# A change to a kernel

A Trainium2 kernel in raw Bass. Each change is traced through the code before it is run; then its result is given, and at the end why.

## The inputs

From the reference program:

~~~python
kernel_name = 'mk_cond_resid_d2_seqx_r2_a05498'
_drawn_inputs = setup_inputs
def setup_inputs(seed: int=0):
    np.random.seed(seed)
    _w = jnp.asarray
    def _rec_inputs():
        import jax
        import jax.numpy as jnp
        _rk = jax.random.key(seed)
        x = -0.000125 + 0.9999 * jax.random.normal(jax.random.fold_in(_rk, 1), (32, 128, 512), jnp.float32)
        _lenS = 128 - jax.random.randint(jax.random.fold_in(_rk, 7), (32,), 0, max(1, 128 // 4) + 1, jnp.int32)
        _lenS2 = 128 - jax.random.randint(jax.random.fold_in(_rk, 8), (32,), 0, max(1, 128 // 4) + 1, jnp.int32)
        cond_1024 = -0.00493535 + 1.00056 * jax.random.normal(jax.random.fold_in(_rk, 11), (32, 512), jnp.float32)
        return (x, cond_1024)
    x, cond_1024 = _rec_inputs()
    def _L0_cond_setup():
        import jax, jax.numpy as jnp
        import numpy as np
        N, T, D, H = (64, 256, 512, 512)
        key = jax.random.key(seed)
        k1, k2, k3, k4 = jax.random.split(key, 4)
        x = jax.random.normal(k1, (N, T, D), dtype=jnp.float32)
        h0 = jax.random.normal(k2, (N, H), dtype=jnp.float32)
        Wx = jax.random.normal(k3, (D, H), dtype=jnp.float32) / np.sqrt(D)
        Wh = jax.random.normal(k4, (H, H), dtype=jnp.float32) / np.sqrt(H)
        b = jnp.zeros((H,), dtype=jnp.float32)
        return {'x': x, 'h0': h0, 'Wx': Wx, 'Wh': Wh, 'b': b}
    _L0_cond_all = _L0_cond_setup()
    _L0_cond_in = {k: v for k, v in _L0_cond_all.items() if k in ('Wx', 'Wh', 'b')}
    del _L0_cond_all
    def _L1_cond_setup():
        import jax, jax.numpy as jnp
        import numpy as np
        import math
        N, T, D, H = (64, 256, 512, 512)
        key = jax.random.key(seed)
        k1, k2, k3, k4 = jax.random.split(key, 4)
        x = jax.random.normal(k1, (N, T, D), dtype=jnp.float32)
        h0 = jax.random.normal(k2, (N, H), dtype=jnp.float32)
        Wx = jax.random.normal(k3, (D, 4 * H), dtype=jnp.float32) / math.sqrt(D)
        Wh = jax.random.normal(k4, (H, 4 * H), dtype=jnp.float32) / math.sqrt(H)
        b = jnp.zeros((4 * H,), dtype=jnp.float32)
        return {'x': x, 'h0': h0, 'Wx': Wx, 'Wh': Wh, 'b': b}
    _L1_cond_all = _L1_cond_setup()
    _L1_cond_in = {k: v for k, v in _L1_cond_all.items() if k in ('Wx', 'Wh', 'b')}
    del _L1_cond_all
    return {'x': x, 'cond_1024': cond_1024, 'L0_cond_Wx': _L0_cond_in['Wx'], 'L0_cond_Wh': _L0_cond_in['Wh'], 'L0_cond_b': _L0_cond_in['b'], 'L1_cond_Wx': _L1_cond_in['Wx'], 'L1_cond_Wh': _L1_cond_in['Wh'], 'L1_cond_b': _L1_cond_in['b']}
def setup_inputs(seed=0):
    import zlib
    import numpy as np
    out = dict(_drawn_inputs(seed))
    spreads = {'L0_cond_b': (0.0, 0.1), 'L1_cond_b': (0.0, 0.295)}
    factors = {}
    for name, (base, spread) in spreads.items():
        noise = np.random.default_rng([zlib.crc32(name.encode()), seed]).standard_normal(out[name].shape)
        drawn = base * np.exp(spread * noise) if base else spread * noise
        out[name] = jnp.asarray(drawn.astype(out[name].dtype))
    for name, factor in factors.items():
        out[name] = (out[name] * factor).astype(out[name].dtype)
    return out
~~~

## The kernel

This version passes the check below. Parts that the changes do not touch are left out, as marked.

~~~python
from contextlib import ExitStack
import concourse.bass as bass
from concourse import mybir
ALU = mybir.AluOpType
ACT = mybir.ActivationFunctionType
F32 = mybir.dt.float32
F32R = mybir.dt.float32r
F16 = mybir.dt.float16
I32 = mybir.dt.int32
P = 128
TG = 4
DMA = 16
LAG = 6
NX = 8
S0 = 8
G0 = S0 // TG
R0 = 24
RG = R0 // TG
def rnn_lstm_kernel(nc, x, h0, WxR, WhR, bR, WxL, WhL, bL, out):
    B, T, D = x.shape
    H = WhR.shape[0]
    J = H // P
    G = WhL.shape[1] // H
    GH = G * H
    GU = G * P
    NG = T // TG
    assert D == H and B * J == P and TG * B == P and J == TG and GU == 512 and B == 32
    ctx = ExitStack()
    with ctx:
        def sb(name, shape, dt=F32):
            return ctx.enter_context(nc.sbuf_tensor(name, shape, dt))
        def bank(name):
            return ctx.enter_context(nc.psum_tensor(name, [P, 512], F32))
        def sem(name):
            return ctx.enter_context(nc.semaphore(name))
# ... lines 36 to 69 left out
        hT_lo = sb("hT_lo", [P, J, B], F16)
        peaks = sb("peaks", [P, 10 + NG])
        peak_col = sb("peak_col", [P, 1])
        peak_diag = sb("peak_diag", [P, 8])
        ident = sb("ident", [P, P])
        ones = sb("ones", [P, P])
        w_peak = sb("w_peak", [P, 2])
        w_power = sb("w_power", [P, 2])
        w_inverse = sb("w_inverse", [P, 2])
        w_scale = sb("w_scale", [P, 2])
        w_unit = sb("w_unit", [P, 1])
        g_bound = sb("g_bound", [P, NG])
        g_power = sb("g_power", [P, NG])
        unscale = sb("unscale", [P, NG])
        g_inverse = sb("g_inverse", [P, 2, NG])
        g_scale = sb("g_scale", [P, 2, NG])
        r_peak = sb("r_peak", [P, 2])
        r_power = sb("r_power", [P, 2])
        r_inverse = sb("r_inverse", [P, 2])
        r_scale = sb("r_scale", [P, 2])
        r_unit = sb("r_unit", [P, 1])
        unscale_r = sb("unscale_r", [P, NG])
        g_inverse_r = sb("g_inverse_r", [P, 2, NG])
        g_scale_r = sb("g_scale_r", [P, 2, NG])
        OF_H, OF_X = 0, 1
        X_PEAK = 8
        R_PEAK = 8 + NG
        wxr_again = wxl_raw[0]
        halves_r = [[whl_raw[of][:, :].bitcast(F16)[:, part * GH:(part + 1) * GH] for part in (0, 1)] for of in (0, 1)]
        xT_late = wxl_raw[1][:, 0:J * TG * B].rearrange("p (k t b) -> p k t b", k=J, t=TG)
        hT_r_hi, hT_r_lo = [wxl_raw[2][:, i * P:(i + 1) * P].bitcast(F16)[:, 0:J * B].rearrange("p (k b) -> p k b", k=J)
                            for i in (0, 1)]
        x16 = [[wxl_raw[3][:, (2 * part + i) * 2 * P:(2 * part + i + 1) * 2 * P].bitcast(F16).rearrange("p (k m) -> p k m", k=J)
# ... lines 103 to 128 left out
        w_step = [sem("whl_scale_step"), sem("wxl_scale_step")]
# ... lines 130 to 135 left out
        scale_step = sem("scale_step")
# ... lines 137 to 145 left out
        r_step = sem("rnn_weight_scale_step")
        r_scale_step = sem("rnn_scale_step")
# ... lines 148 to 175 left out
        FIRST, END = -9, T + LAG
        WXR_AT = -6
        MAX_AT = {0: [0], 1: [1], 2: [2], 3: [3], 5: [4], 6: [5, 6], 7: [7]}
        SCALE_AT = {OF_H: 4, OF_X: 8}
        W_HIGH_AT = {4: [(OF_H, 0)], 5: [(OF_H, 1)], 6: [(OF_H, 2)], 7: [(OF_H, 3)],
                     9: [(OF_X, 0), (OF_X, 1)], 10: [(OF_X, 2)], 11: [(OF_X, 3)]}
        W_LOW_AT = {5: [(OF_H, 0)], 8: [(OF_H, 1), (OF_H, 2)], 9: [(OF_H, 3)],
                    10: [(OF_X, 0), (OF_X, 1)], 11: [(OF_X, 2)], 12: [(OF_X, 3)]}
        HALVES_AT = {1: (1, 0), 2: (1, 1), 3: (2, 0), 4: (2, 1)}
        W_STEPS = 5
        X_STEPS = 6
        R_STEPS = 5
        RX_STEPS = 4
        BATCHES = [(G0, 2)] + [(g, 4) for g in range(4, NG, 4)]
        BATCH_AT = [10, 17] + [TG * g - 4 for g, _ in BATCHES[2:]]
        R_SCALE_AT = 18
        R_PEAK_AT = {13: OF_H, 16: OF_X}
        R_HIGH_AT = {20: OF_H, 21: OF_X}
        R_LOW_AT = {21: OF_H, 22: OF_X}
        PEAK_AT = {-5: 0, 1: 1, 3: 2, 7: 3, 11: 4, 13: 5, 14: 6, 15: 7, 18: 8}
        PEAK_AT.update({4 * g - 17: g for g in range(9, NG)})
        EXCHANGE = {OF_H: 0, OF_X: 1}
        EXCHANGE_R = 4
        def exchange_x(i):
            return i + 2 if i < 2 else i + 3
        def batch_of(g):
            return 0 if g < 4 else g // 4
        raw = [whl_raw, wxl_raw]
        split = [whl, wxl]
        def wait(eng, s, value):
            if value > 0:
                eng.wait_ge(s, value)
        def group(step):
            return step // TG, step % TG
        def sliced_dram(t, first):
            v = t.rearrange("b t (j u) -> j b t u", j=J)
            return [v[j, :, first:first + TG, :] for j in range(J)]
        def chunk_rows(w, k):
            return w.rearrange("(p k) n -> k p n", k=J)[k]
        def by_chunk(v):
            return v.rearrange("p (l k) -> p k l", k=J)
        def quarter(j):
            return slice(j * B, (j + 1) * B)
        def xT_of(g):
            return xT_late if g >= RG and g % 2 == 1 else xT
        def weights_free(eng):
            eng.wait_ge(xl_mm, S0)
            eng.wait_ge(w_split[OF_X], J)
        def x_loaded(eng, g):
            eng.wait_ge(x_in[g % NX], DMA * J * (g // NX + 1))
        block = ctx.enter_context(nc.Block())
        def load_x(eng, g):
            for j, src in enumerate(sliced_dram(x, g * TG)):
                eng.dma_start(xb[g % NX][quarter(j), :, :], src).then_inc(x_in[g % NX], DMA)
        @block.sync
        def _(sp):
            def load_chunk(dst, w, k, loaded):
                sp.dma_start(dst, chunk_rows(w, k)).then_inc(loaded, DMA)
# ... lines 234 to 257 left out
            for g in range(NG):
# ... lines 259 to 264 left out
                if g + NX < NG:
                    sp.wait_ge(stored, DMA * J * (g + 1))
                    load_x(sp, g + NX)
            sp.wait_ge(stored, DMA * J * NG)
        @block.gpsimd
        def _(pool):
# ... lines 271 to 275 left out
            def add_out(s):
                g, t = group(s)
                pool.wait_ge(lstm_h, s + 1)
                nc.gpsimd.tensor_tensor(xb[g % NX][:, t, :], xb[g % NX][:, t, :], h_l[s % 2][:, :], ALU.add).then_inc(out_done, 1)
            def add_y(r):
                g, t = group(r)
                if t == 0:
                    x_loaded(pool, g)
                    pool.wait_ge(x_turned, g + 1)
                    pool.wait_ge(x_peaked, g + 1)
                pool.wait_ge(rnn_h, r + 1)
                nc.gpsimd.tensor_tensor(xb[g % NX][:, t, :], xb[g % NX][:, t, :], h_r[r % 2][:, :], ALU.add).then_inc(y_done, 1)
            def add_bias(r):
                g, t = group(r)
                if r == 0:
                    pool.wait_ge(s_bias_r, DMA)
                pool.wait_ge(xr_out, r + 1)
                nc.gpsimd.tensor_tensor(xr[g % 2][:, t, :], xr[g % 2][:, t, :], bias_r[:, :], ALU.add).then_inc(xr_done, 1)
            def add_bias_r16(r):
                pool.wait_ge(r16_out, r - R0 + 1)
                nc.gpsimd.tensor_tensor(xr[r % 2][:, 0, :], xr[r % 2][:, 0, :], bias_r[:, :], ALU.add).then_inc(r16_sum, 1)
            def add_yT(r):
                g, t = group(r)
                if t == 0:
                    pool.wait_ge(x_turned, g + 1)
                    wait(pool, y_split, g - 1 - G0)
                pool.wait_ge(rnn_hT, r + 2)
                nc.gpsimd.tensor_tensor(yT[g % 2][:, :, t, :], xT_of(g)[:, :, t, :], hT_r[:, :, :], ALU.add).then_inc(yT_done, 1)
# ... lines 304 to 314 left out
        def _(act):
            def split_wxr(k):
                act.wait_ge(s_wxr[k], DMA)
                nc.scalar.activation(wxr_hi[:, k, :], wxr_raw[:, k * H:(k + 1) * H], ACT.Copy).then_inc(wxr_high, 1)
            def x_hi(g):
                act.wait_ge(x_turned, g + 1)
                wait(act, xr_mm, g - 1)
                nc.scalar.activation(xT_hi[g % 2][:, :, :].rearrange("p k m -> p (k m)"),
                                     xT_of(g)[:, :, :, :].rearrange("p k t b -> p (k t b)"), ACT.Copy).then_inc(x_high, 1)
            def x16_hi(g):
                act.wait_ge(x_turned, g + 1)
                act.wait_ge(r_scale_step, RX_STEPS * batch_of(g))
                if g == RG:
                    weights_free(act)
                wait(act, x16_mm, TG * (g - 1) - R0)
                nc.scalar.activation(x16[0][g % 2], xT_of(g)[:, :, :, :].rearrange("p k t b -> p k (t b)"), ACT.Copy,
                                     scale=g_scale_r[:, OF_X, g:g + 1]).then_inc(x16_high, 1)
            def y_hi(g):
                if g < RG:
                    act.wait_ge(y_turned, g + 1)
                else:
                    act.wait_ge(yT_done, TG * (g + 1) - R0)
                act.wait_ge(scale_step, X_STEPS * (batch_of(g) + 1))
                wait(act, xl_mm, TG * (g - 1))
                nc.scalar.activation(yT_hi[g % 2][:, :, :, :].rearrange("p k t b -> p (k t b)"),
                                     yT[g % 2][:, :, :, :].rearrange("p k t b -> p (k t b)"), ACT.Copy,
                                     scale=g_scale[:, OF_X, g:g + 1]).then_inc(y_high, 1)
            def row_out(r):
                g, t = group(r)
                act.wait_ge(xr_mm, g + 1)
                wait(act, rnn_pre, r - 2 * TG + 1)
                for j in range(J):
                    done = nc.scalar.activation(xr[g % 2][quarter(j), t, :], ps_xr[g % 2][quarter(t), j * P:(j + 1) * P], ACT.Copy)
                done.then_inc(xr_out, 1)
            def weight_high(of, k):
                act.wait_ge(w_step[of], W_STEPS)
                nc.scalar.activation(split[of][0][k][:, :], raw[of][k][:, :], ACT.Copy,
                                     scale=w_scale[:, of:of + 1]).then_inc(w_high[of], 1)
            def rnn_weight_high(of):
                act.wait_ge(r_step, R_STEPS)
                act.wait_ge(lstm_mm, S0)
                act.wait_ge(w_split[OF_H], J)
                src = wxr_again[:, :] if of == OF_X else whr[:, :, :].rearrange("p k n -> p (k n)")
                nc.scalar.activation(halves_r[of][0], src, ACT.Copy, scale=r_scale[:, of:of + 1]).then_inc(r_high, 1)
            def other_half_out(r):
                g, t = group(r)
                act.wait_ge(rnn_mm, r + 1)
                act.wait_ge(rnn_pre, r - 1)
                nc.scalar.activation(xr[r % 2][0:64, 0, :], ps_r16[r % 2][64:128, 0:P], ACT.Copy, scale=unscale_r[64:128, g:g + 1])
                nc.scalar.activation(xr[r % 2][64:128, 0, :], ps_r16[r % 2][0:64, P:2 * P], ACT.Copy,
                                     scale=unscale_r[0:64, g:g + 1]).then_inc(r16_out, 1)
            def rnn_h_hi(r):
                g = (r + 1) // TG
                act.wait_ge(rnn_hT, r + 2)
                act.wait_ge(rnn_mm, r + 1)
                if r == R0 - 1:
                    weights_free(act)
                act.wait_ge(r_scale_step, RX_STEPS * batch_of(g))
                nc.scalar.activation(hT_r_hi[:, :, :], hT_r[:, :, :], ACT.Copy, scale=g_scale_r[:, OF_H, g:g + 1]).then_inc(rnn_hi, 1)
            def gate_values(s):
                act.wait_ge(lstm_pre, 2 * s + 1)
                nc.scalar.activation(gates[:, 0:2 * P], pre_l[:, 0:2 * P], ACT.Sigmoid).then_inc(lstm_act, 1)
                act.wait_ge(lstm_pre, 2 * s + 2)
                nc.scalar.activation(gates[:, 3 * P:GU], pre_l[:, 3 * P:GU], ACT.Tanh).then_inc(lstm_act, 1)
                nc.scalar.activation(gates[:, 2 * P:3 * P], pre_l[:, 2 * P:3 * P], ACT.Sigmoid).then_inc(lstm_act, 1)
            def cell_tanh(s):
                act.wait_ge(lstm_c, s + 1)
                nc.scalar.activation(tanh_c[:, :], c[:, :], ACT.Tanh).then_inc(lstm_act, 1)
            def rnn_tanh(r):
                act.wait_ge(rnn_pre, r + 1)
                wait(act, y_done, r - 1)
                nc.scalar.activation(h_r[r % 2][:, :], pre_r[:, :], ACT.Tanh).then_inc(rnn_h, 1)
            for k in range(FIRST, END):
# ... lines 388 to 391 left out
                if R0 <= k < T:
                    other_half_out(k)
                if t == 2 and RG <= n + 1 < NG:
                    x16_hi(n + 1)
                if k >= R0 and t == 0 and G0 <= n - 1 < NG:
# ... lines 397 to 417 left out
        def _(dve):
            nc.vector.memset(c[:, :], 0.0).then_inc(c_zero, 1)
            def start_state():
                dve.wait_ge(s_h0, DMA)
                nc.vector.transpose(hT_r[:, :, :], by_chunk(h0n[:, :])).then_inc(rnn_hT, 1)
                nc.vector.transpose(h0T[:, :].rearrange("p (k b) -> p k b", k=J), by_chunk(h0n[:, :])).then_inc(h0_turned, 1)
            def split_wxr(k):
                dve.wait_ge(wxr_high, k + 1)
                nc.vector.tensor_tensor(wxr_lo[:, k, :], wxr_raw[:, k * H:(k + 1) * H], wxr_hi[:, k, :].bitcast(F32),
                                        ALU.subtract).then_inc(wxr_split, 1)
            def turn_x(g):
                x_loaded(dve, g)
                wait(dve, x_split, min(g, RG))
                wait(dve, x16_split, g - 1 - RG)
                wait(dve, yT_done, TG * (g - 1) - R0)
                if g == RG + 1:
                    weights_free(dve)
                nc.vector.transpose(xT_of(g)[:, :, :, :].rearrange("p k t b -> p t k b"),
                                    xb[g % NX][:, :, :].rearrange("p t (l k) -> p t k l", k=J)).then_inc(x_turned, 1)
            def x_lo(g):
                dve.wait_ge(x_high, g + 1)
                nc.vector.tensor_tensor(xT_lo[g % 2][:, :, :].rearrange("p k m -> p (k m)"),
                                        xT_of(g)[:, :, :, :].rearrange("p k t b -> p (k t b)"),
                                        xT_hi[g % 2][:, :, :].rearrange("p k m -> p (k m)").bitcast(F32),
                                        ALU.subtract).then_inc(x_split, 1)
            def x16_lo(g):
                dve.wait_ge(x16_high, g - RG + 1)
                nc.vector.scalar_tensor_tensor(out=x16[1][g % 2], in0=xT_of(g)[:, :, :, :].rearrange("p k t b -> p k (t b)"),
                                               scalar=g_scale_r[:, OF_X, g:g + 1], in1=x16[0][g % 2],
                                               op0=ALU.mult, op1=ALU.subtract).then_inc(x16_split, 1)
            def peak_of_x(g):
                x_loaded(dve, g)
                nc.vector.tensor_reduce(peaks[:, X_PEAK + g:X_PEAK + g + 1], xb[g % NX][:, :, :].rearrange("p t u -> p (t u)"),
                                        mybir.AxisListType.X, ALU.max, apply_absolute_value=True).then_inc(x_peaked, 1)
            def turn_y(g):
                dve.wait_ge(y_done, TG * (g + 1))
                wait(dve, xl_mm, min(TG * (g - 1), S0))
                wait(dve, y_split, g - 1 - G0)
                nc.vector.transpose(yT[g % 2][:, :, :, :].rearrange("p k t b -> p t k b"),
                                    xb[g % NX][:, :, :].rearrange("p t (l k) -> p t k l", k=J)).then_inc(y_turned, 1)
            def y_lo(g):
                dve.wait_ge(y_high, g - G0 + 1)
                nc.vector.scalar_tensor_tensor(out=yT_lo[g % 2][:, :, :, :].rearrange("p k t b -> p (k t b)"),
                                               in0=yT[g % 2][:, :, :, :].rearrange("p k t b -> p (k t b)"),
                                               scalar=g_scale[:, OF_X, g:g + 1],
                                               in1=yT_hi[g % 2][:, :, :, :].rearrange("p k t b -> p (k t b)"),
                                               op0=ALU.mult, op1=ALU.subtract).then_inc(y_split, 1)
            def spread(exchange, n):
                dve.wait_ge(peaks_T, exchange + 1)
                nc.vector.tensor_reduce(peak_col[0:n, :], ps_pk[0:n, 0:P], mybir.AxisListType.X, ALU.max).then_inc(peaks_col, 1)
                dve.wait_ge(peaks_col, exchange + 1)
                if exchange == 0:
                    dve.wait_ge(ident_done, 1)
                nc.vector.tensor_scalar(peak_diag[0:n, 0:n], ident[0:n, 0:n], peak_col[0:n, :], None, ALU.mult).then_inc(peaks_diag, 1)
            def weight_scale(of):
                col, done = slice(of, of + 1), w_step[of]
                dve.wait_ge(peaks_all, EXCHANGE[of] + 1)
                nc.vector.tensor_reduce(w_peak[:, col], ps_pk[:, P:P + J], mybir.AxisListType.X, ALU.max).then_inc(done, 1)
                dve.wait_ge(done, 1)
                nc.vector.tensor_scalar(w_peak[:, col], w_peak[:, col], 2.0 ** -60, None, ALU.max).then_inc(done, 1)
                dve.wait_ge(done, 2)
                nc.vector.tensor_scalar(w_power[:, col].bitcast(I32), w_peak[:, col].bitcast(I32), 0x7F800000, None,
                                        ALU.bitwise_and).then_inc(done, 1)
                dve.wait_ge(done, 3)
                nc.vector.tensor_scalar(w_inverse[:, col], w_power[:, col], 2.0 ** -14, None, ALU.mult).then_inc(done, 1)
                dve.wait_ge(done, 4)
                nc.vector.reciprocal(w_scale[:, col], w_inverse[:, col]).then_inc(done, 1)
                dve.wait_ge(done, 5)
                if of == OF_X:
                    dve.wait_ge(w_step[OF_H], W_STEPS)
                    nc.vector.tensor_scalar(w_unit[:, :], w_inverse[:, 0:1], w_inverse[:, 1:2], 2.0 ** -14, ALU.max,
                                            ALU.mult).then_inc(done, 1)
                    dve.wait_ge(done, W_STEPS + 1)
            def rnn_weight_scale():
                dve.wait_ge(peaks_all, EXCHANGE_R + 1)
                nc.vector.tensor_scalar(r_peak[:, :], ps_pk[:, P:P + 2], 2.0 ** -60, None, ALU.max).then_inc(r_step, 1)
                dve.wait_ge(r_step, 1)
                nc.vector.tensor_scalar(r_power[:, :].bitcast(I32), r_peak[:, :].bitcast(I32), 0x7F800000, None,
                                        ALU.bitwise_and).then_inc(r_step, 1)
                dve.wait_ge(r_step, 2)
                nc.vector.tensor_scalar(r_inverse[:, :], r_power[:, :], 2.0 ** -14, None, ALU.mult).then_inc(r_step, 1)
                dve.wait_ge(r_step, 3)
                nc.vector.reciprocal(r_scale[:, :], r_inverse[:, :]).then_inc(r_step, 1)
                nc.vector.tensor_scalar(r_unit[:, :], r_inverse[:, 0:1], r_inverse[:, 1:2], 2.0 ** -14, ALU.max,
                                        ALU.mult).then_inc(r_step, 1)
                dve.wait_ge(r_step, 5)
            def x_scale(i):
                (first, count), done = BATCHES[i], scale_step
                cols = slice(first, first + count)
                dve.wait_ge(peaks_all, exchange_x(i) + 1)
                nc.vector.tensor_scalar(g_bound[:, cols], ps_pk[:, P:P + count], 1.0, None, ALU.add).then_inc(done, 1)
                dve.wait_ge(done, X_STEPS * i + 1)
                nc.vector.tensor_scalar(g_power[:, cols].bitcast(I32), g_bound[:, cols].bitcast(I32), 0x7F800000, None,
                                        ALU.bitwise_and).then_inc(done, 1)
                dve.wait_ge(done, X_STEPS * i + 2)
                nc.vector.tensor_scalar(unscale[:, cols], g_power[:, cols], w_unit[:, :], None, ALU.mult).then_inc(done, 1)
                dve.wait_ge(done, X_STEPS * i + 3)
                nc.vector.tensor_scalar(g_inverse[:, 0, cols], unscale[:, cols], w_scale[:, 0:1], None, ALU.mult).then_inc(done, 1)
                nc.vector.tensor_scalar(g_inverse[:, 1, cols], unscale[:, cols], w_scale[:, 1:2], None, ALU.mult).then_inc(done, 1)
                dve.wait_ge(done, X_STEPS * i + 5)
                nc.vector.reciprocal(g_scale[:, :, cols], g_inverse[:, :, cols]).then_inc(done, 1)
            def x_scale_r(i):
                (first, count), done = BATCHES[i], r_scale_step
                cols, before = slice(first, first + count), RX_STEPS * (i - 1)
                dve.wait_ge(r_step, R_STEPS)
                dve.wait_ge(scale_step, X_STEPS * i + 2)
                nc.vector.tensor_scalar(unscale_r[:, cols], g_power[:, cols], r_unit[:, :], None, ALU.mult).then_inc(done, 1)
                dve.wait_ge(done, before + 1)
                nc.vector.tensor_scalar(g_inverse_r[:, 0, cols], unscale_r[:, cols], r_scale[:, 0:1], None, ALU.mult).then_inc(done, 1)
                nc.vector.tensor_scalar(g_inverse_r[:, 1, cols], unscale_r[:, cols], r_scale[:, 1:2], None, ALU.mult).then_inc(done, 1)
                dve.wait_ge(done, before + 3)
                nc.vector.reciprocal(g_scale_r[:, :, cols], g_inverse_r[:, :, cols]).then_inc(done, 1)
            def rnn_weight_peak(of):
                if of == OF_X:
                    dve.wait_ge(s_wxr_again, DMA)
                src = wxr_again[:, :] if of == OF_X else whr[:, :, :].rearrange("p k n -> p (k n)")
                nc.vector.tensor_reduce(peaks[:, R_PEAK + of:R_PEAK + of + 1], src, mybir.AxisListType.X, ALU.max,
                                        apply_absolute_value=True).then_inc(r_peaked, 1)
            def rnn_weight_low(of):
                dve.wait_ge(r_high, of + 1)
                src = wxr_again[:, :] if of == OF_X else whr[:, :, :].rearrange("p k n -> p (k n)")
                nc.vector.scalar_tensor_tensor(out=halves_r[of][1], in0=src, scalar=r_scale[:, of:of + 1], in1=halves_r[of][0],
                                               op0=ALU.mult, op1=ALU.subtract).then_inc(r_split, 1)
            def weight_low(of, k):
                dve.wait_ge(w_high[of], k + 1)
                nc.vector.scalar_tensor_tensor(out=split[of][1][k][:, :], in0=raw[of][k][:, :], scalar=w_scale[:, of:of + 1],
                                               in1=split[of][0][k][:, :], op0=ALU.mult, op1=ALU.subtract).then_inc(w_split[of], 1)
            def weight_peak(i):
                of, k = i // J, i % J
                dve.wait_ge((s_whl, s_wxl)[of][k], DMA)
                nc.vector.tensor_reduce(peaks[:, i:i + 1], raw[of][k][:, :], mybir.AxisListType.X, ALU.max,
                                        apply_absolute_value=True).then_inc(w_peaked, 1)
            def cell(s):
# ... lines 551 to 554 left out
                for half in (0, 1):
                    cols = slice(half * 2 * P, (half + 1) * 2 * P)
                    nc.vector.scalar_tensor_tensor(out=pre_l[:, cols], in0=ps_l[s % 2][:, cols],
                                                   scalar=1.0 if s < S0 else unscale[:, g:g + 1],
                                                   in1=bias_l[:, cols], op0=ALU.mult, op1=ALU.add).then_inc(lstm_pre, 1)
                dve.wait_ge(lstm_act, 4 * s + 1)
                if s == 0:
                    dve.wait_ge(c_zero, 1)
                wait(dve, lstm_c, s)
                nc.vector.tensor_tensor(fc[:, :], gates[:, P:2 * P], c[:, :], ALU.mult).then_inc(lstm_fc, 1)
                dve.wait_ge(lstm_act, 4 * s + 2)
                nc.vector.tensor_tensor(ig[:, :], gates[:, 0:P], gates[:, 3 * P:GU], ALU.mult).then_inc(lstm_fc, 1)
                dve.wait_ge(lstm_fc, 2 * s + 2)
                nc.vector.tensor_tensor(c[:, :], fc[:, :], ig[:, :], ALU.add).then_inc(lstm_c, 1)
            def hidden(s):
                n = s + 2 - S0
                dve.wait_ge(lstm_act, 4 * s + 4)
                if 0 < n and s + 1 < T:
                    g = (s + 1) // TG
                    factor = g_scale[:, OF_H, g:g + 1]
                    if n == 1:
                        dve.wait_ge(scale_step, X_STEPS)
                    wait(dve, lstm_hT_hi, n - 1)
                    nc.vector.scalar_tensor_tensor(out=h_hi[:, :], in0=gates[:, 2 * P:3 * P], scalar=factor, in1=tanh_c[:, :],
                                                   op0=ALU.mult, op1=ALU.mult).then_inc(lstm_hi, 1)
                    dve.wait_ge(lstm_hi, n)
                    nc.vector.transpose(hT_hi[:, :, :], by_chunk(h_hi[:, :])).then_inc(lstm_hT_hi, 1)
                wait(dve, out_done, s - 1)
                nc.vector.tensor_tensor(h_l[s % 2][:, :], gates[:, 2 * P:3 * P], tanh_c[:, :], ALU.mult).then_inc(lstm_h, 1)
                dve.wait_ge(lstm_h, s + 1)
                if n <= 0:
                    nc.vector.transpose(hT_l[:, :, :], by_chunk(h_l[s % 2][:, :])).then_inc(lstm_hT, 1)
                elif s + 1 < T:
                    wait(dve, lstm_hT_lo, n - 1)
                    nc.vector.scalar_tensor_tensor(out=h_lo[:, :], in0=h_l[s % 2][:, :], scalar=factor, in1=h_hi[:, :],
                                                   op0=ALU.mult, op1=ALU.subtract).then_inc(lstm_lo, 1)
                    dve.wait_ge(lstm_lo, n)
                    nc.vector.transpose(hT_lo[:, :, :], by_chunk(h_lo[:, :])).then_inc(lstm_hT_lo, 1)
            def rnn_add(r):
                g, t = group(r)
                dve.wait_ge(xr_done, r + 1)
                dve.wait_ge(rnn_mm, r + 1)
                nc.vector.tensor_tensor(pre_r[:, :], ps_r[:, 0:P], xr[g % 2][:, t, :], ALU.add).then_inc(rnn_pre, 1)
            def rnn_add_r16(r):
                g, t = group(r)
                dve.wait_ge(r16_sum, r - R0 + 1)
                for m in (0, 1):
                    half = slice(64 * m, 64 * (m + 1))
                    last = nc.vector.scalar_tensor_tensor(out=pre_r[half, :], in0=ps_r16[r % 2][half, m * P:(m + 1) * P],
                                                          scalar=unscale_r[half, g:g + 1], in1=xr[r % 2][half, 0, :],
                                                          op0=ALU.mult, op1=ALU.add)
                last.then_inc(rnn_pre, 1)
            def rnn_h_lo(r):
                g, n = (r + 1) // TG, r + 2 - R0
                dve.wait_ge(rnn_hi, n)
                nc.vector.scalar_tensor_tensor(out=hT_r_lo[:, :, :].rearrange("p k b -> p (k b)"),
                                               in0=hT_r[:, :, :].rearrange("p k b -> p (k b)"),
                                               scalar=g_scale_r[:, OF_H, g:g + 1],
                                               in1=hT_r_hi[:, :, :].rearrange("p k b -> p (k b)"),
                                               op0=ALU.mult, op1=ALU.subtract).then_inc(rnn_lo, 1)
            def rnn_turn(r):
                dve.wait_ge(rnn_h, r + 1)
                wait(dve, yT_done, r - R0)
                nc.vector.transpose(hT_r[:, :, :], by_chunk(h_r[r % 2][:, :])).then_inc(rnn_hT, 1)
            for k in range(FIRST, END):
                n, t = k // TG, k % TG
                if 0 <= k - LAG < T:
                    cell(k - LAG)
                if 0 <= k < R0:
                    rnn_add(k)
                if R0 <= k < T:
                    rnn_h_lo(k - 1)
                if 0 <= k - LAG < T:
                    hidden(k - LAG)
                if 0 <= k < R0:
                    rnn_turn(k)
                if R0 <= k < T:
                    rnn_add_r16(k)
                if t == 0 and G0 <= n - 1 < NG:
                    y_lo(n - 1)
                if t == 1 and 0 <= n + 2 < RG and n + 2 != 1:
                    turn_x(n + 2)
                if t == 1 and RG <= n + 1 < NG:
                    turn_x(n + 1)
                if t == 2 and 0 <= n + 2 < RG and n + 2 != 1:
                    x_lo(n + 2)
                if t == 2 and RG <= n + 1 < NG:
                    x16_lo(n + 1)
                if t == 3 and 0 <= n < RG:
# ... lines 644 to 647 left out
                    rnn_turn(k)
                for of, at in SCALE_AT.items():
                    if k == at:
                        spread(EXCHANGE[of], J)
                for of, chunk in W_LOW_AT.get(k, []):
                    weight_low(of, chunk)
                for of, at in SCALE_AT.items():
                    if k == at:
                        weight_scale(of)
                if k - 1 in BATCH_AT:
                    x_scale(BATCH_AT.index(k - 1))
                if k - 1 == R_SCALE_AT:
                    rnn_weight_scale()
                    x_scale_r(1)
                if k - 1 in BATCH_AT[2:]:
                    x_scale_r(BATCH_AT.index(k - 1))
                if k in BATCH_AT:
                    spread(exchange_x(BATCH_AT.index(k)), BATCHES[BATCH_AT.index(k)][1])
                if k == R_SCALE_AT:
                    spread(EXCHANGE_R, 2)
                if k in R_PEAK_AT:
                    rnn_weight_peak(R_PEAK_AT[k])
                if k in R_LOW_AT:
                    rnn_weight_low(R_LOW_AT[k])
                if k == 0:
                    turn_x(1)
                for i in MAX_AT.get(k, []):
# ... lines 675 to 682 left out
        def _(pe):
            def gate_slice(w, j):
                return w[:, :].rearrange("p (g j u) -> p j g u", j=J, u=P)[:, j, :, :]
# ... lines 686 to 710 left out
            def recurrent_r(r):
                if r == 0:
                    pe.wait_ge(s_whr, DMA * J)
                pe.wait_ge(rnn_hT, r + 1)
                for k in range(J):
                    for j in range(J):
                        last = nc.tensor.matmul(ps_r[quarter(j), 0:P], hT_r[:, k, :], whr[:, k, j * P:(j + 1) * P],
                                                start=(k == 0), stop=(k == J - 1))
                last.then_inc(rnn_mm, 1)
            def product_l(s):
                g, t = group(s)
                wait(pe, lstm_pre, 2 * (s - 1))
                if s < S0:
                    if t == 0:
                        pe.wait_ge(y_turned, g + 1)
                    for k in range(J):
                        if s == 0:
                            pe.wait_ge(s_wxl[k], DMA)
                            pe.wait_ge(s_whl[k], DMA)
                        for j in range(J):
                            last = nc.tensor.matmul(ps_l[s % 2][quarter(j), :], yT[g % 2][:, k, t, :], gate_slice(wxl_raw[k], j),
                                                    start=(k == 0), stop=False)
                    last.then_inc(xl_mm, 1)
                    return
                if s == S0:
                    pe.wait_ge(w_split[OF_X], J)
                if t == 0:
                    pe.wait_ge(y_split, g - G0 + 1)
                for y_part, w_part in ((0, 0), (0, 1), (1, 0)):
                    for k in range(J):
                        for j in range(J):
                            last = nc.tensor.matmul(ps_l[s % 2][quarter(j), :], (yT_hi, yT_lo)[y_part][g % 2][:, k, t, :],
                                                    gate_slice(wxl[w_part][k], j), start=(y_part == w_part == 0 and k == 0),
                                                    stop=False)
                last.then_inc(xl_mm, 1)
            def product_r(g, first, last):
                if first == 0:
                    pe.wait_ge(x_split, g + 1)
                    wait(pe, xr_out, TG * (g - 1))
                ps = ps_xr[g % 2][:, :]
                for k in range(first, last):
# ... lines 752 to 759 left out
            def quadrant_of_r16(w, chunk, c):
                return w[:, chunk * H:(chunk + 1) * H].rearrange("p (m c u) -> p c m u", m=2, c=2)[:, c, :, :]
            def recurrent_r16(r):
                pe.wait_ge(rnn_hi, r + 1 - R0)
                for h_part, w_part in ((0, 0), (0, 1), (1, 0)):
                    if h_part == 1:
                        pe.wait_ge(rnn_lo, r + 1 - R0)
                    for k in (0, 1):
                        for p in (0, 1):
                            for c in (0, 1):
                                last = nc.tensor.matmul(ps_r16[r % 2][quarter(2 * p + c), 0:2 * P],
                                                        (hT_r_hi, hT_r_lo)[h_part][:, 2 * p + k, :],
                                                        quadrant_of_r16(halves_r[OF_H][w_part], 2 * p + k, c), start=False,
                                                        stop=(h_part == 1 and k == 1))
                last.then_inc(rnn_mm, 1)
            def product_r16(r):
                g, t = group(r)
                if r == R0:
                    pe.wait_ge(r_split, 2)
                if t == 0:
                    pe.wait_ge(x16_split, g - RG + 1)
                pe.wait_ge(rnn_pre, r - 1)
                for x_part, w_part in ((0, 0), (0, 1), (1, 0)):
                    for k in (0, 1):
                        for p in (0, 1):
                            for c in (0, 1):
                                last = nc.tensor.matmul(ps_r16[r % 2][quarter(2 * p + c), 0:2 * P],
                                                        x16[x_part][g % 2][:, 2 * p + k, t * B:(t + 1) * B],
                                                        quadrant_of_r16(halves_r[OF_X][w_part], 2 * p + k, c),
                                                        start=(x_part == w_part == 0 and k == 0), stop=False)
                last.then_inc(x16_mm, 1)
            def turn_peaks(exchange, cols):
                if exchange == 0:
                    pe.wait_ge(ident_done, 1)
                nc.tensor.matmul(ps_pk[0:cols.stop - cols.start, 0:P], peaks[:, cols], ident[:, :], start=True,
                                 stop=True).then_inc(peaks_T, 1)
            def spread_peaks(exchange, n):
                if exchange == 0:
                    pe.wait_ge(ones_done, 1)
                pe.wait_ge(peaks_diag, exchange + 1)
                nc.tensor.matmul(ps_pk[:, P:P + n], ones[0:n, :], peak_diag[0:n, 0:n], start=True, stop=True).then_inc(peaks_all, 1)
            for k in range(FIRST, END):
                n, t = k // TG, k % TG
                if 0 <= k - LAG < T:
                    recurrent_l(k - LAG)
                if 0 <= k < R0:
                    recurrent_r(k)
                for of, at in SCALE_AT.items():
                    if k == at:
                        pe.wait_ge(w_peaked, J * (of + 1))
                        if of == OF_X:
                            pe.wait_ge(w_step[OF_H], 1)
                        turn_peaks(EXCHANGE[of], slice(J * of, J * (of + 1)))
                if k - 1 in BATCH_AT:
                    i = BATCH_AT.index(k - 1)
                    spread_peaks(exchange_x(i), BATCHES[i][1])
                if k - 1 == R_SCALE_AT:
                    spread_peaks(EXCHANGE_R, 2)
                if k in BATCH_AT:
                    i = BATCH_AT.index(k)
                    first, count = BATCHES[i]
                    pe.wait_ge(x_peaked, first + count)
                    pe.wait_ge(w_step[OF_X], 1)
                    wait(pe, scale_step, X_STEPS * i)
                    if i == 2:
                        pe.wait_ge(r_step, 1)
                    turn_peaks(exchange_x(i), slice(X_PEAK + first, X_PEAK + first + count))
                if k == R_SCALE_AT:
                    pe.wait_ge(r_peaked, 2)
                    pe.wait_ge(scale_step, X_STEPS + 1)
                    turn_peaks(EXCHANGE_R, slice(R_PEAK, R_PEAK + 2))
                if 0 <= k - LAG + 1 < T:
                    product_l(k - LAG + 1)
                for of, at in SCALE_AT.items():
                    if k == at:
                        spread_peaks(EXCHANGE[of], J)
                if t == 0 and 0 <= n + 1 < RG and n + 1 not in (1, 2):
                    product_r(n + 1, 0, J)
                if k in HALVES_AT:
                    g, half = HALVES_AT[k]
                    product_r(g, half * J // 2, (half + 1) * J // 2)
                if R0 <= k < T:
                    recurrent_r16(k)
                if R0 <= k + 1 < T:
                    product_r16(k + 1)
_INS = ["x", "cond_1024", "L0_cond_Wx", "L0_cond_Wh", "L0_cond_b", "L1_cond_Wx", "L1_cond_Wh", "L1_cond_b"]
def kernel(**inputs):
    import numpy as np
    import concourse.bacc as bacc
    from concourse.bass_utils import run_bass_kernel_spmd
    nc = bacc.Bacc("TRN2", target_bir_lowering=False, num_devices=1)
    arrays, args = {}, []
    for name in _INS:
        a = np.ascontiguousarray(inputs[name])
        arrays[f"in_{name}"] = a
        args.append(nc.dram_tensor(f"in_{name}", a.shape, mybir.dt.from_np(a.dtype), kind="ExternalInput").ap())
    shape = inputs["x"].shape
    out = nc.dram_tensor("out_0", shape, F32, kind="ExternalOutput").ap()
    rnn_lstm_kernel(nc, *args, out)
    r = run_bass_kernel_spmd(nc, [arrays], core_ids=[0])
    return r.results[0]["out_0"]
~~~

## The check

Each version is built for the chip and then run in the instruction-level simulator with its race detector on. The run must end, and the outputs must be finite and agree with the reference within bounds. A version can fail by a data race, a semaphore race, a deadlock, NaN or inf, wrong values, a read of memory that it has not written, or a refusal by the build. The simulator fills memory that was never written with NaN and refuses most reads of bytes that still belong to an earlier tile.

## Change 1, to the kernel above

~~~diff
--- before.py
+++ after.py
@@ -77,20 +77,17 @@
         w_power = sb("w_power", [P, 2])
         w_inverse = sb("w_inverse", [P, 2])
         w_scale = sb("w_scale", [P, 2])
-        w_unit = sb("w_unit", [P, 1])
         g_bound = sb("g_bound", [P, NG])
         g_power = sb("g_power", [P, NG])
-        unscale = sb("unscale", [P, NG])
-        g_inverse = sb("g_inverse", [P, 2, NG])
-        g_scale = sb("g_scale", [P, 2, NG])
+        factors = sb("factors", [P, 6])
+        g_products = sb("g_products", [P, 6, NG])
+        g_inverses = sb("g_inverses", [P, 6, NG])
         r_peak = sb("r_peak", [P, 2])
         r_power = sb("r_power", [P, 2])
         r_inverse = sb("r_inverse", [P, 2])
         r_scale = sb("r_scale", [P, 2])
-        r_unit = sb("r_unit", [P, 1])
-        unscale_r = sb("unscale_r", [P, NG])
-        g_inverse_r = sb("g_inverse_r", [P, 2, NG])
-        g_scale_r = sb("g_scale_r", [P, 2, NG])
+        unscale, unscale_r = g_products[:, 0, :], g_products[:, 3, :]
+        g_scale, g_scale_r = g_inverses[:, 1:3, :], g_inverses[:, 4:6, :]
         OF_H, OF_X = 0, 1
         X_PEAK = 8
         R_PEAK = 8 + NG
@@ -183,11 +180,11 @@
                     10: [(OF_X, 0), (OF_X, 1)], 11: [(OF_X, 2)], 12: [(OF_X, 3)]}
         HALVES_AT = {1: (1, 0), 2: (1, 1), 3: (2, 0), 4: (2, 1)}
         W_STEPS = 5
-        X_STEPS = 6
-        R_STEPS = 5
-        RX_STEPS = 4
+        X_STEPS = 4
+        R_STEPS = 6
+        RX_STEPS = 2
         BATCHES = [(G0, 2)] + [(g, 4) for g in range(4, NG, 4)]
-        BATCH_AT = [10, 17] + [TG * g - 4 for g, _ in BATCHES[2:]]
+        BATCH_AT = [10, 17] + [TG * g - 5 for g, _ in BATCHES[2:]]
         R_SCALE_AT = 18
         R_PEAK_AT = {13: OF_H, 16: OF_X}
         R_HIGH_AT = {20: OF_H, 21: OF_X}
@@ -198,6 +195,11 @@
         EXCHANGE_R = 4
         def exchange_x(i):
             return i + 2 if i < 2 else i + 3
+        def rnn_scales(eng, g):
+            if batch_of(g) == 1:
+                eng.wait_ge(r_scale_step, RX_STEPS)
+            else:
+                eng.wait_ge(scale_step, X_STEPS * (batch_of(g) + 1))
         def batch_of(g):
             return 0 if g < 4 else g // 4
         raw = [whl_raw, wxl_raw]
@@ -323,7 +325,7 @@
                                      xT_of(g)[:, :, :, :].rearrange("p k t b -> p (k t b)"), ACT.Copy).then_inc(x_high, 1)
             def x16_hi(g):
                 act.wait_ge(x_turned, g + 1)
-                act.wait_ge(r_scale_step, RX_STEPS * batch_of(g))
+                rnn_scales(act, g)
                 if g == RG:
                     weights_free(act)
                 wait(act, x16_mm, TG * (g - 1) - R0)
@@ -369,7 +371,7 @@
                 act.wait_ge(rnn_mm, r + 1)
                 if r == R0 - 1:
                     weights_free(act)
-                act.wait_ge(r_scale_step, RX_STEPS * batch_of(g))
+                rnn_scales(act, g)
                 nc.scalar.activation(hT_r_hi[:, :, :], hT_r[:, :, :], ACT.Copy, scale=g_scale_r[:, OF_H, g:g + 1]).then_inc(rnn_hi, 1)
             def gate_values(s):
                 act.wait_ge(lstm_pre, 2 * s + 1)
@@ -469,6 +471,11 @@
                 if exchange == 0:
                     dve.wait_ge(ident_done, 1)
                 nc.vector.tensor_scalar(peak_diag[0:n, 0:n], ident[0:n, 0:n], peak_col[0:n, :], None, ALU.mult).then_inc(peaks_diag, 1)
+            def unit_and_products(first, inverse, scale, done, steps):
+                unit = factors[:, first:first + 1]
+                nc.vector.tensor_scalar(unit, inverse[:, 0:1], inverse[:, 1:2], 2.0 ** -14, ALU.max, ALU.mult).then_inc(done, 1)
+                dve.wait_ge(done, steps + 1)
+                nc.vector.tensor_scalar(factors[:, first + 1:first + 3], scale[:, :], unit, None, ALU.mult).then_inc(done, 1)
             def weight_scale(of):
                 col, done = slice(of, of + 1), w_step[of]
                 dve.wait_ge(peaks_all, EXCHANGE[of] + 1)
@@ -485,9 +492,7 @@
                 dve.wait_ge(done, 5)
                 if of == OF_X:
                     dve.wait_ge(w_step[OF_H], W_STEPS)
-                    nc.vector.tensor_scalar(w_unit[:, :], w_inverse[:, 0:1], w_inverse[:, 1:2], 2.0 ** -14, ALU.max,
-                                            ALU.mult).then_inc(done, 1)
-                    dve.wait_ge(done, W_STEPS + 1)
+                    unit_and_products(0, w_inverse, w_scale, done, W_STEPS)
             def rnn_weight_scale():
                 dve.wait_ge(peaks_all, EXCHANGE_R + 1)
                 nc.vector.tensor_scalar(r_peak[:, :], ps_pk[:, P:P + 2], 2.0 ** -60, None, ALU.max).then_inc(r_step, 1)
@@ -498,10 +503,8 @@
                 nc.vector.tensor_scalar(r_inverse[:, :], r_power[:, :], 2.0 ** -14, None, ALU.mult).then_inc(r_step, 1)
                 dve.wait_ge(r_step, 3)
                 nc.vector.reciprocal(r_scale[:, :], r_inverse[:, :]).then_inc(r_step, 1)
-                nc.vector.tensor_scalar(r_unit[:, :], r_inverse[:, 0:1], r_inverse[:, 1:2], 2.0 ** -14, ALU.max,
-                                        ALU.mult).then_inc(r_step, 1)
-                dve.wait_ge(r_step, 5)
-            def x_scale(i):
+                unit_and_products(3, r_inverse, r_scale, r_step, 4)
+            def x_power(i):
                 (first, count), done = BATCHES[i], scale_step
                 cols = slice(first, first + count)
                 dve.wait_ge(peaks_all, exchange_x(i) + 1)
@@ -509,24 +512,20 @@
                 dve.wait_ge(done, X_STEPS * i + 1)
                 nc.vector.tensor_scalar(g_power[:, cols].bitcast(I32), g_bound[:, cols].bitcast(I32), 0x7F800000, None,
                                         ALU.bitwise_and).then_inc(done, 1)
-                dve.wait_ge(done, X_STEPS * i + 2)
-                nc.vector.tensor_scalar(unscale[:, cols], g_power[:, cols], w_unit[:, :], None, ALU.mult).then_inc(done, 1)
-                dve.wait_ge(done, X_STEPS * i + 3)
-                nc.vector.tensor_scalar(g_inverse[:, 0, cols], unscale[:, cols], w_scale[:, 0:1], None, ALU.mult).then_inc(done, 1)
-                nc.vector.tensor_scalar(g_inverse[:, 1, cols], unscale[:, cols], w_scale[:, 1:2], None, ALU.mult).then_inc(done, 1)
-                dve.wait_ge(done, X_STEPS * i + 5)
-                nc.vector.reciprocal(g_scale[:, :, cols], g_inverse[:, :, cols]).then_inc(done, 1)
-            def x_scale_r(i):
-                (first, count), done = BATCHES[i], r_scale_step
-                cols, before = slice(first, first + count), RX_STEPS * (i - 1)
+            def scales(i, kinds, done, step):
+                first, count = BATCHES[i]
+                cols, shape = slice(first, first + count), [P, kinds.stop - kinds.start, count]
+                nc.vector.tensor_tensor(g_products[:, kinds, cols], g_power[:, cols].unsqueeze(1).broadcast_to(shape),
+                                        factors[:, kinds].unsqueeze(2).broadcast_to(shape), ALU.mult).then_inc(done, 1)
+                dve.wait_ge(done, step + 1)
+                nc.vector.reciprocal(g_inverses[:, kinds, cols], g_products[:, kinds, cols]).then_inc(done, 1)
+            def x_scale(i):
+                dve.wait_ge(w_step[OF_X], W_STEPS + 2)
+                dve.wait_ge(scale_step, X_STEPS * i + 2)
+                scales(i, slice(0, 3) if i < 2 else slice(0, 6), scale_step, X_STEPS * i + 2)
+            def x_scale_r():
                 dve.wait_ge(r_step, R_STEPS)
-                dve.wait_ge(scale_step, X_STEPS * i + 2)
-                nc.vector.tensor_scalar(unscale_r[:, cols], g_power[:, cols], r_unit[:, :], None, ALU.mult).then_inc(done, 1)
-                dve.wait_ge(done, before + 1)
-                nc.vector.tensor_scalar(g_inverse_r[:, 0, cols], unscale_r[:, cols], r_scale[:, 0:1], None, ALU.mult).then_inc(done, 1)
-                nc.vector.tensor_scalar(g_inverse_r[:, 1, cols], unscale_r[:, cols], r_scale[:, 1:2], None, ALU.mult).then_inc(done, 1)
-                dve.wait_ge(done, before + 3)
-                nc.vector.reciprocal(g_scale_r[:, :, cols], g_inverse_r[:, :, cols]).then_inc(done, 1)
+                scales(1, slice(3, 6), r_scale_step, 0)
             def rnn_weight_peak(of):
                 if of == OF_X:
                     dve.wait_ge(s_wxr_again, DMA)
@@ -655,12 +654,12 @@
                     if k == at:
                         weight_scale(of)
                 if k - 1 in BATCH_AT:
-                    x_scale(BATCH_AT.index(k - 1))
+                    x_power(BATCH_AT.index(k - 1))
+                if k - 2 in BATCH_AT:
+                    x_scale(BATCH_AT.index(k - 2))
                 if k - 1 == R_SCALE_AT:
                     rnn_weight_scale()
-                    x_scale_r(1)
-                if k - 1 in BATCH_AT[2:]:
-                    x_scale_r(BATCH_AT.index(k - 1))
+                    x_scale_r()
                 if k in BATCH_AT:
                     spread(exchange_x(BATCH_AT.index(k)), BATCHES[BATCH_AT.index(k)][1])
                 if k == R_SCALE_AT:
@@ -820,13 +819,13 @@
                     first, count = BATCHES[i]
                     pe.wait_ge(x_peaked, first + count)
                     pe.wait_ge(w_step[OF_X], 1)
-                    wait(pe, scale_step, X_STEPS * i)
+                    wait(pe, scale_step, X_STEPS * (i - 1) + 2)
                     if i == 2:
                         pe.wait_ge(r_step, 1)
                     turn_peaks(exchange_x(i), slice(X_PEAK + first, X_PEAK + first + count))
                 if k == R_SCALE_AT:
                     pe.wait_ge(r_peaked, 2)
-                    pe.wait_ge(scale_step, X_STEPS + 1)
+                    pe.wait_ge(scale_step, X_STEPS + 2)
                     turn_peaks(EXCHANGE_R, slice(R_PEAK, R_PEAK + 2))
                 if 0 <= k - LAG + 1 < T:
                     product_l(k - LAG + 1)
~~~

### Trace

1. Hunks in order.
 - Buffers: `w_unit`, `unscale`, `g_inverse`, `g_scale`, `r_unit`, `unscale_r`, `g_inverse_r` and `g_scale_r` become slices of `factors` [P,6], `g_products` [P,6,NG] and `g_inverses` [P,6,NG].
 - Constants: `X_STEPS` 6 to 4, `R_STEPS` 5 to 6, `RX_STEPS` 4 to 2; `BATCH_AT` from `TG * g - 4` to `TG * g - 5` for batches 2 and up.
 - `rnn_scales` replaces the `r_scale_step` waits in `x16_hi` and `rnn_h_hi`.
 - `unit_and_products` is new, called from `weight_scale` and `rnn_weight_scale`.
 - `x_scale` is split into `x_power` and `x_scale` over `scales`; `x_scale_r` now serves batch 1 only.
 - The Vector loop runs `x_power` at BATCH_AT+1 and `x_scale` at BATCH_AT+2.
 - Tensor waits: `X_STEPS * (i - 1) + 2` and `X_STEPS + 2` on `scale_step`, guarding `ps_pk`.

2. Sizes: T = 128, so NG = 32, G0 = 2, RG = 6. BATCHES is (2,2), (4,4), (8,4), ..., (28,4). The new BATCH_AT is 10, 17, 27, 43, 59, 75, 91, 107; the old one had 28, 44, and so on.

3. Do the aliases name written bytes? `unscale` is product row 0, `g_scale` is inverse rows 1:3, `unscale_r` is product row 3, `g_scale_r` is inverse rows 4:6. `scales` with kinds 0:3, 3:6 or 0:6 writes exactly those rows. Inverse rows 0 and 3 are written and not used. The arithmetic is the old product reassociated, g_power·(unit·scale), with masked powers of two and their reciprocals, so it gives the same values in this range.

4. Is `factors` ready? In `weight_scale(OF_X)` the five steps are followed by the unit as step 6, `dve.wait_ge(done, steps + 1)`, and columns 1:3 as step 7. `x_scale` waits `w_step[OF_X]` at W_STEPS + 2 = 7. On the RNN side the reciprocal is step 4, the unit step 5, the wait is 5, and the products are step 6. `x_scale_r` waits 6 at k = 19, before any kinds 0:6 at k = 29. These writes are fenced by counts.

5. Are the operands legal? The `tensor_tensor` takes `g_power[:, cols]` broadcast over kinds and `factors[:, kinds]` broadcast over columns, both of shape [P,3 or 6,2 or 4], fp32 in SBUF, starting at partition 0. Steps of 0 on later dimensions leave the partition dimension intact. The quadrants agree, so the Vector hang condition for two SBUF inputs does not arise.

6. Do the `scale_step` counts hold? Batch i has power steps 4i+1 and 4i+2, and product and reciprocal steps 4i+3 and 4i+4. `x_scale` waits 4i+2, and `scales` waits step+1 = 4i+3 before the reciprocal. `y_hi` waits 4(batch+1). `rnn_scales` waits `r_scale_step` 2 for batch 1 and 4(batch+1) for later ones. Each batch completes before the next starts: i = 0 at k = 11 and 12, i = 1 at 18 and 19, i = 2 at 28 and 29.

7. Is `ps_pk` free when it is rewritten? For i = 1 the Tensor wait is 2, for i = 2 it is 6 plus `r_step` 1, for i = 3 it is 10. Of a batch's four `scale_step` steps only 4i+1 reads `ps_pk`, so each wait covers it. For the RNN exchange at k = 18 the wait is 6, met by `x_power(1)` in Vector trip 18. That call sits after `rnn_add(18)`, whose `rnn_mm` comes from `recurrent_r(18)`, placed before the wait on Tensor. No cycle there.

8. What does moving a batch one trip earlier ask for? On Tensor at k = 27, i = 2: `pe.wait_ge(x_peaked, first + count)` is `x_peaked` ≥ 12. `x_peaked` is raised only in `peak_of_x`, once a group, so groups 0 to 11 must be done. `PEAK_AT.update({4 * g - 17: g ...})` puts group 9 at 19, group 10 at 23 and group 11 at 4·11 − 17 = 27. The twelfth increment therefore belongs to Vector trip 27, the same trip number. With the old 28 it was one trip earlier.

9. Where in Vector trip 27 does `peak_of_x(11)` stand? Its call is in left-out lines. The loop is printed without a gap from its head through `if t == 3 and 0 <= n < RG:`, and no peak call is there. So the call lies in the first gap after that line, or in the gap after `MAX_AT`. Both follow `if R0 <= k < T: rnn_add_r16(k)`; the exact place does not matter.

10. Can `rnn_add_r16(27)` finish before the Tensor wait passes? It needs `dve.wait_ge(r16_sum, r - R0 + 1)`, that is 4. The fourth `r16_sum` comes from `add_bias_r16(27)`, which waits `r16_out` ≥ 4. That is raised by `other_half_out(27)`, which waits `rnn_mm` ≥ 28.
 `rnn_mm` has 24 increments from `recurrent_r(0..23)` and one each from `recurrent_r16(24..27)`. The 28th is from `recurrent_r16(27)`.

11. Where is `recurrent_r16(27)` on Tensor? It is nearly last in trip 27: `if R0 <= k < T: recurrent_r16(k)`, after the `if k in BATCH_AT:` block and `product_l`. A semaphore wait in Tensor's own stream stands before it, and the PE only pulls weight loads ahead, while matmuls stay in program order by the Trainium skill's TensorE page. So `recurrent_r16(27)` cannot pass the blocked wait.

12. The cycle closes. Tensor trip 27 waits for `x_peaked` 12; that is `peak_of_x(11)` on Vector; Vector stands at `rnn_add_r16(27)` for `r16_sum` 4; that stands on Activation's `other_half_out(27)` for `rnn_mm` 28; that is `recurrent_r16(27)`, behind the Tensor wait. No timing breaks it.

13. Were earlier batches safe from this? Batch 0 at k = 10 needs 4 peaks, the last at 7. Batch 1 at k = 17 needs 8, the last at 15. Batch 3 at k = 43 needs group 15 at 4·15 − 17 = 43, the same cycle again. The first meeting is k = 27.

14. Weighing: step numbers, aliases, broadcasts and `ps_pk` reuse all check out. The shift of `BATCH_AT` to `TG * g - 5` without any change of `PEAK_AT` gives a circular wait at trip 27 on every schedule, provided `peak_of_x` is keyed by `k` as the table's name implies. The left-out parts of `cell`, `recurrent_l` and `product_r` do not bear on it. The forecast is a deadlock.

Verdict before the run: it deadlocks (chance of passing: 4 in 100).

### Result

The version deadlocked.

~~~text
DeadlockException: Deadlock detected!
simulate(): machine quiescent with 17 timeline(s) still parked — deadlock:
  core 0 I-118: parked on SemWait { wait: SyncWait { sync_type: semaphore, id: 184, ant_name: Some("out_step"), wait_mode: sem_ge_imm, wait_value: Some(8), wait_reg: None }, receive_overhead_ns: 0 }
  core 0 I-1733: parked on SemWait { wait: SyncWait { sync_type: semaphore, id: 146, ant_name: Some("scale_step"), wait_mode: sem_ge_imm, wait_value: Some(4), wait_reg: None }, receive_overhead_ns: 4 }
  core 0 I-4344: parked on SemWait { wait: SyncWait { sync_type: semaphore, id: 170, ant_name: Some("y_high"), wait_mode: sem_ge_imm, wait_value: Some(1), wait_reg: None }, receive_overhead_ns: 7 }
  core 0 I-483: parked on SemWait { wait: SyncWait { sync_type: semaphore, id: 178, ant_name: Some("lstm_h"), wait_mode: sem_ge_imm, wait_value: Some(8), wait_reg: None }, receive_overhead_ns: 35 }
[cut]
~~~

## Trying a fix

The shown part of the cut message puts the cycle at trip 12, earlier than the trace's. `y_hi(2)` waits for `scale_step` 4 (I-1733); `y_lo(2)` waits for `y_high` 1 (I-4344). Vector calls `y_lo(2)` in trip 12, ahead of `x_scale(0)`, which the new `k - 2 in BATCH_AT` puts in that same trip, since `BATCH_AT[0]` is 10. Only `x_scale(0)` raises counts 3 and 4. `lstm_h` 8 follows: `hidden(7)` is trip 13. Batch 0 must start at 9, finishing in trip 11; its four peaks are in by trip 7. Step 12's cycle likely hides behind this one: each later batch's last peak shares its exchange's trip. Restoring `- 4` would put `x_scale` behind `x16_lo` in trip 30, so that peak must move one trip earlier.

~~~diff
--- before.py
+++ after.py
@@ -185,5 +185,5 @@
         RX_STEPS = 2
         BATCHES = [(G0, 2)] + [(g, 4) for g in range(4, NG, 4)]
-        BATCH_AT = [10, 17] + [TG * g - 5 for g, _ in BATCHES[2:]]
+        BATCH_AT = [9, 17] + [TG * g - 5 for g, _ in BATCHES[2:]]
         R_SCALE_AT = 18
         R_PEAK_AT = {13: OF_H, 16: OF_X}
@@ -191,5 +191,5 @@
         R_LOW_AT = {21: OF_H, 22: OF_X}
         PEAK_AT = {-5: 0, 1: 1, 3: 2, 7: 3, 11: 4, 13: 5, 14: 6, 15: 7, 18: 8}
-        PEAK_AT.update({4 * g - 17: g for g in range(9, NG)})
+        PEAK_AT.update({4 * g - 17 - (g % TG == 3): g for g in range(9, NG)})
         EXCHANGE = {OF_H: 0, OF_X: 1}
         EXCHANGE_R = 4
~~~

Batch 0 exchanges in trip 9, after `weight_scale(OF_X)` in trip 8, and `x_scale(0)` runs in trip 11, before `y_lo(2)`. Groups 11, 15, 19 and so on are measured in trips 26, 42, 58, before Tensor asks for them, and no `PEAK_AT` key collides. Group 11's load needs group 3 stored, whose last hidden state comes in trip 21; the left-out Pool order is the remaining risk. Counts and memory are unchanged, so a pass is likely. Chance of passing: 83 in 100.

The patched version passed the check.

The run confirms the cure, in the simulator and not on a chip: batch 0's scales are ready before `y_lo(2)`. It gives up one trip before batch 0's exchange. The `PEAK_AT` hunk was not tested alone; it rests on left-out `peak_of_x` calls. "each later batch's last peak" holds from batch 2: batch 1's is 15 against 17. "Batch 0 must start at 9" is too strict: calling `x_scale(0)` ahead of `y_lo(2)` in trip 12 would also break the reported cycle. So is "must move": `turn_peaks` behind `recurrent_r16` would also break step 12's cycle. It would not be enough if `peak_of_x` is called in the gap after `MAX_AT`, since `spread` stands before that gap and waits for `peaks_T`.

## Why change 1 failed

A result that an earlier instruction of the same in-order engine needs through another engine has to be issued before that instruction. The code's order of waits decides this. The first kernel ran all of `x_scale(0)` in trip 11, a trip ahead of `y_lo(2)`. The Trainium skill's PSUM page calls the Vector queue strict FIFO, so a chip would hang as well.

The trace in hindsight. The outcome was reached by a wrong cause: step 12 decided for a cycle at trip 27, but Vector stops in trip 12.

Step 14, "gives a circular wait at trip 27 on every schedule": false, since the run stops at trip 12. Step 6, "Each batch completes before the next starts: i = 0 at k = 11 and 12": false, batch 0 stops at step 2 of 4. Step 6 noted that `y_hi` waits 4(batch+1) without placing `y_lo`.

The trip 27 cycle holds by recount (group 11 peaks at 27, `rnn_mm` 28) but was not run; it rests on the left-out call of `peak_of_x`. The patched version lacks it if that call is keyed by `k`: group 11's peak moves to trip 26.

To carry over. When a producer is moved later, look through all that the same in-order engine issues between its old and its new place for an instruction that needs its result through another engine, in every batch from the first on.
